# A change to a kernel

A Trainium2 kernel in raw Bass. Each change is traced through the code before it is run; then its result is given, and at the end why.

## The inputs

From the reference program:

~~~python
kernel_name = 'mk_sandwich_d2_jaxref_r8_494bf6'
~~~

The reference program's inputs, by name, type and shape:

~~~text
L0_attn_video: float32 [8, 512, 128]
L0_attn_Wq: float32 [128, 128]
L0_attn_bq: float32 [128]
L0_attn_Wk: float32 [128, 128]
L0_attn_bk: float32 [128]
L0_attn_Wv: float32 [128, 128]
L0_attn_bv: float32 [128]
L0_attn_Wo: float32 [128, 128]
L0_attn_bo: float32 [128]
L0_attn_proj: float32 [32, 8]
L0_attn_W1: float32 [512, 128]
L0_attn_b1: float32 [512]
L0_attn_W2: float32 [128, 512]
L0_attn_b2: float32 [128]
L0_attn_g2: float32 [128]
L0_attn_be2: float32 [128]
L0_attn_g3: float32 [128]
L0_attn_be3: float32 [128]
L0_ffn_in_proj_w: float32 [384, 128]
L0_ffn_in_proj_b: float32 [384]
L0_ffn_out_proj_w: float32 [128, 128]
L0_ffn_out_proj_b: float32 [128]
L0_ffn_gate_w: float32 [8, 128]
L0_ffn_gate_b: float32 [8]
L0_ffn_expert_w: float32 [8, 128, 128]
L0_ffn_expert_b: float32 [8, 128]
L0_ffn_ln1_w: float32 [128]
L0_ffn_ln1_b: float32 [128]
L0_ffn_ln2_w: float32 [128]
L0_ffn_ln2_b: float32 [128]
L1_attn_Wq: float32 [128, 128]
L1_attn_Wk: float32 [128, 128]
L1_attn_Wv: float32 [128, 128]
L1_attn_Wo: float32 [128, 128]
L1_attn_We: float32 [16, 128]
L1_ffn_gate_W: float32 [8, 128]
L1_ffn_w1_e: float32 [8, 128, 512]
L1_ffn_w3_e: float32 [8, 128, 512]
L1_ffn_w2_e: float32 [8, 512, 128]
L1_ffn_w1_s: float32 [8, 128, 64]
L1_ffn_w3_s: float32 [8, 128, 64]
L1_ffn_w2_s: float32 [8, 64, 128]
~~~

## The kernel

This version passes the check below. Parts that the changes do not touch are left out, as marked.

~~~python
from collections import namedtuple
from contextlib import ExitStack
import concourse.bass as bass
from concourse import mybir
F32 = mybir.dt.float32
F32R = mybir.dt.float32r
BF16 = mybir.dt.bfloat16
I32, U32 = mybir.dt.int32, mybir.dt.uint32
ALU = mybir.AluOpType
ACT = mybir.ActivationFunctionType
AXX = mybir.AxisListType.X
RMAX = bass.bass_isa.ReduceOp.max
# ... lines 13 to 17 left out
F = 512
FC = F // P
# ... lines 20 to 65 left out
def ln_apply(nc, ch, dst, src, mv, rstd):
    for t in range(T):
        ch.do(nc.vector.tensor_scalar(dst[:, t, :], src[:, t, :], mv[:, t, 0:1], rstd[:, t:t + 1],
                                      ALU.subtract, ALU.mult))
# ... lines 70 to 85 left out
def performer_layer(nc, X, Y, ident, w, consts, padded, room, front, later_loads):
    ctx = ExitStack()
    with ctx:
# ... lines 89 to 100 left out
        w1, w2 = sb("w1", [P, F]), sb("w2", [P, FC, D])
        bq, bk, bv, b1 = sb("bq", [P, 1]), sb("bk", [P, 1]), sb("bv", [P, 1]), sb("b1", [P, FC])
# ... lines 103 to 117 left out
        hT = [room.vaug[c // 2][:].rearrange("p s t j k -> p (s t j k)")[:, c % 2 * S:(c % 2 + 1) * S] for c in range(FC)]
# ... lines 119 to 147 left out
        uses, place = {"dve": [], "act": []}, {}
        for b in range(-2, B + 4):
            for who in uses:
                for name, late, n in IN_ROUND[who]:
                    if within(b - late):
                        for k in range(n):
                            place[name, b - late, k] = who, len(uses[who])
                            uses[who].append((name, b - late, k))
# ... lines 156 to 188 left out
        def _(pe):
            def claim(name, c, k=0):
                who, n = place[name, c, k]
                if n >= RB:
                    pe.wait_ge(*emptied(*uses[who][n - RB]))
# ... lines 194 to 250 left out
            def contexts(m):
                dst = held[FOR_CM]
                if m >= 2:
                    pe.wait_ge(h_ready, (m - 2) * FC + FOR_CM + 1)
# ... lines 255 to 297 left out
            def widen(e):
                pe.wait_ge(x1T_ready, e + 1)
                for c in range(FC):
# ... lines 301 to 309 left out
            def narrow(e):
                dst = held[FOR_W2]
                pe.wait_ge(h_ready, e * FC + FC)
                for t in range(T):
                    for c in range(FC):
                        last = nc.tensor.matmul(tile(dst, t), hT[c][:, t * P:(t + 1) * P], w2[:, c, :], start=c == 0, stop=c == FC - 1)
# ... lines 316 to 471 left out
        def _(dve):
# ... lines 473 to 511 left out
            def shift_keys(m):
# ... lines 513 to 516 left out
                for t in range(T):
                    if m and t == 0:
                        dve.wait_ge(cm_ps, m)
                    nc.vector.tensor_tensor(feat(kp[:, t, :]), feat(held[t][:]), each(ck[:, t, :], M), ALU.subtract).then_inc(kx_used, 1)
            def shift_queries(m, pair):
# ... lines 522 to 529 left out
                for t in (2 * pair, 2 * pair + 1):
                    if m and t == 0:
                        dve.wait_ge(qpT_ps, m * T)
                    nc.vector.tensor_tensor(feat(qp[:, t, :]), feat(bank("qx", m, t)[:]), each(cq[:, t, :], M), ALU.subtract).then_inc(qx_used, 1)
# ... lines 534 to 668 left out
        def _(act):
# ... lines 670 to 679 left out
            def keep_input(f):
# ... lines 681 to 683 left out
                nc.scalar.activation(yT[:], bank("yT", f)[:], ACT.Copy).then_inc(yT_ready, 1)
            def keep_projected(f):
# ... lines 686 to 696 left out
                nc.scalar.activation(v[f % 2][:], by_token(bank("v", f)), ACT.Copy).then_inc(v_ready, 1)
            def keep_lengths(f):
# ... lines 699 to 701 left out
                nc.scalar.activation(dgT[:], bank("dg", f)[0:64, :], ACT.Copy, scale=0.5 * DH ** -0.5).then_inc(dgT_ready, 1)
            def place_lengths(f):
# ... lines 704 to 707 left out
                nc.scalar.activation(dg[f % 2][:], bank("dgt", f)[:, 0:T * 64].rearrange("p (t k) -> p t k", t=T), ACT.Copy).then_inc(dg_ready, 1)
# ... lines 709 to 723 left out
            def keep_contexts(m):
                act.wait_ge(cx_ps, m + 1)
                nc.scalar.activation(cx[:], bank("cx", m)[:, 0:2 * P].rearrange("p (k m) -> p k m", k=2), ACT.Copy).then_inc(cx_ready, 1)
            def keep_x1(e):
                act.wait_ge(x1T_ps, e + 1)
                if e:
                    act.wait_ge(h_ps, e * FC)
                nc.scalar.activation(x1T[:], bank("x1T", e)[:], ACT.Copy).then_inc(x1T_ready, 1)
            def rectify(e):
                if e:
                    act.wait_ge(w2_ps, e)
                for c in range(FC):
                    act.wait_ge(h_ps, e * FC + c + 1)
# ... lines 737 to 825 left out
def attention_layer(nc, X, Y, ident, w, consts, causal, held, room=None):
# ... lines 827 to 851 left out
    with ctx:
# ... lines 853 to 873 left out
        cut, cutT = sb("cut", [P, 2, GH * T], F32 if causal else F32R), sb("cutT", [P, 32], F32 if causal else F32R)
# ... lines 875 to 927 left out
        spot = {use: (uses, n) for uses in (ring, side, lent) for n, use in enumerate(uses)}
        assert len(spot) == len(ring) + len(side) + len(lent) == B * (GH * NG * T + len(AT))
        def banks(name, b, k=0):
            uses, n = spot[name, b, k]
            return uses, n, lent_bank if uses is lent else side_bank if uses is side else s_bank
        def bank(name, b, k=0):
            uses, n, own = banks(name, b, k)
# ... lines 935 to 982 left out
        def on_pool(pool, ch):
# ... lines 984 to 1004 left out
            def halves_of(c, k):
# ... lines 1006 to 1008 left out
                if causal:
# ... lines 1010 to 1012 left out
                    ch.do(nc.gpsimd.tensor_tensor(qk[:, k], qk[:, k], first, ALU.subtract))
# ... lines 1014 to 1016 left out
                    nc.gpsimd.tensor_tensor(third, qk[:, k], second, ALU.subtract).then_inc(low_ready, 1)
# ... lines 1018 to 1020 left out
                nc.gpsimd.tensor_tensor(qk4[:, LOW[k]], qk[:, k], qk4[:, HIGH[k]].bitcast(F32), ALU.subtract).then_inc(low_ready, 1)
            def halves_of_context(c, k):
# ... lines 1023 to 1025 left out
                nc.gpsimd.tensor_tensor(c4[:, LOW[k]], cc[:, k], c4[:, HIGH[k]].bitcast(F32), ALU.subtract).then_inc(c_low, 1)
# ... lines 1027 to 1038 left out
        def on_vector(dve, ch):
# ... lines 1040 to 1080 left out
            def cut_guard(b, g, step):
                n = b * NG + g
                if causal:
# ... lines 1084 to 1086 left out
                    if step == 1:
# ... lines 1088 to 1091 left out
                        nc.vector.tensor_tensor(cut[:, 1], nm[:, g], rounded[:], ALU.subtract).then_inc(ml_ready, 1)
# ... lines 1093 to 1108 left out
                if step == 1:
                    dve.wait_ge(mh_ready, n + 1)
                    nc.vector.tensor_tensor(cut[:, 1], nm[:, g], cut[:, 0].bitcast(F32), ALU.subtract).then_inc(ml_ready, 1)
# ... lines 1112 to 1117 left out
        def on_scalar(act):
# ... lines 1119 to 1126 left out
            def keep_turned(c):
                act.wait_ge(yT_ps, c + 1)
                nc.scalar.activation(yT[:], bank("yT", c)[:], ACT.Copy).then_inc(yT_ready, 1)
            def keep_rotated(c):
                act.wait_ge(rT_ps, c + 1)
                nc.scalar.activation(rT[:], bank("rT", c)[:], ACT.Copy).then_inc(rT_ready, 1)
            def keep_projected(c, k):
# ... lines 1134 to 1139 left out
                else:
                    last = nc.scalar.activation(qk[:, k], src[:], ACT.Copy, scale=1.0 if k else SCALE)
                last.then_inc(qk_kept, 1)
            def keep_context(c):
# ... lines 1144 to 1146 left out
                for k, scale in ((0, 0.1), (1, 1.0)):
                    nc.scalar.activation(cc[:, k], bank("c", c)[0:CE, :], ACT.Copy, scale=scale).then_inc(c_kept, 1)
            def keep_values(c):
# ... lines 1150 to 1152 left out
                nc.scalar.activation(V[:, c % VR * T:(c % VR + 1) * T, :], by_token(bank("v", c)), ACT.Copy).then_inc(v_ready, 1)
            return ScalarSteps(normalise, keep_turned, keep_rotated, keep_projected, keep_context, keep_values)
        def on_tensor(pe):
            def vacated(name, b, k=0):
                uses, n, own = banks(name, b, k)
                if n < len(own):
                    return
                before, b, k = uses[n - len(own)]
# ... lines 1161 to 1428 left out
        def _(act):
# ... lines 1430 to 1436 left out
            def keep_out(b, hf):
# ... lines 1438 to 1440 left out
                nc.scalar.activation(oe[:, hf], o_bank[:], ACT.Copy).then_inc(kept, 1)
            def keep_heads(a, hf):
# ... lines 1443 to 1445 left out
                nc.scalar.activation(ot[:, hf], bank(f"o{hf}", a)[:], ACT.Copy).then_inc(ot_ready, 1)
            def keep_attended(a):
                act.wait_ge(oT_ps, a + 1)
                nc.scalar.activation(oT[:], bank("oT", a)[:], ACT.Copy).then_inc(oT_ready, 1)
            def keep_output(a):
                act.wait_ge(wo_ps, a + 1)
                nc.scalar.activation(r[:], by_token(bank("wo", a)), ACT.Copy).then_inc(r_ready, 1)
# ... lines 1453 to 1581 left out
def shift_logits(nc, ch, lg, red):
    ch.do(nc.vector.tensor_reduce(red[:, :, 0], lg[:], AXX, ALU.max))
    ch.sync()
    return nc.vector.tensor_tensor(lg[:], lg[:], each(red[:, :, 0], NE), ALU.subtract)
# ... lines 1586 to 1612 left out
def gate_tokens(nc, SRC, ident, w, consts, GATES, prefix, experts=None, halves=None, values=None):
    ctx = ExitStack()
    with ctx:
# ... lines 1616 to 1673 left out
        def _(act):
            with act.Fori(0, IT) as i:
                for L in lanes:
                    to = bass.ds((i * WIDE + L) * S, S)
                    act.wait_ge(yT_ps[L], i + 1)
                    nc.scalar.activation(yf[L][:], y_bank[L][:], ACT.Copy).then_inc(yf_ready[L], 1)
                    kept = halves[0][:, to] if halves else values[:, to]
                    nc.scalar.activation(kept, y_bank[L][:], ACT.Copy).then_inc(yT_kept[L], 1)
            if halves:
                for e in range(FIRST):
                    act.wait_ge(staged[e], 48)
                    nc.scalar.activation(high[:, e], stage[e][:], ACT.Copy).then_inc(high_ready, 1)
            else:
                act.wait_ge(lg_ready, 1)
                nc.scalar.activation(lg[:], lg[:], ACT.Exp).then_inc(e_ready, 1)
                with act.Fori(0, IT) as i:
                    for L in lanes:
                        act.wait_ge(gT_ps[L], i + 1)
                        nc.scalar.activation(gT[L][:], small[L][0:NE, :], ACT.Copy).then_inc(gT_ready[L], 1)
        @block.vector
        def _(dve):
            ch = Chain(dve, dve_steps, PER, passed)
            with dve.Fori(0, IT) as i:
                ch.start(i)
                tiles = [bass.ds((i * WIDE + L) * T, T) for L in lanes]
                if halves:
                    for L, last in enumerate(wide_stats(nc, ch, [SRC[:, tiles[L], :] for L in lanes], stats, mv)):
                        last.then_inc(var_ready[L], 1)
                    for L in lanes:
                        x = SRC[:, tiles[L], :]
                        dve.wait_ge(rstd_ready[L], i + 1)
                        for t in range(T):
                            last = nc.vector.tensor_scalar(y[L][:, t, :], x[:, t, :], mv[L][:, t, 0:1], rstd[L][:, t:t + 1],
                                                           ALU.subtract, ALU.mult)
# ... lines 1708 to 1710 left out
                    for L in lanes:
                        to = bass.ds((i * WIDE + L) * S, S)
                        dve.wait_ge(yT_kept[L], i + 1)
                        ch.do(nc.vector.tensor_tensor(halves[1][:, to], yf[L][:], halves[0][:, to].bitcast(F32), ALU.subtract))
# ... lines 1715 to 1727 left out
            if halves:
                for e in range(FIRST):
                    dve.wait_ge(high_ready, e + 1)
                    nc.vector.tensor_tensor(low[:, e], stage[e][:], high[:, e].bitcast(F32), ALU.subtract).then_inc(low_ready, 1)
# ... lines 1732 to 1787 left out
def mixture_layer(nc, X, Y, ident, weights, w, consts, front):
# ... lines 1789 to 1803 left out
    with ctx:
# ... lines 1805 to 1964 left out
        def _(dve):
# ... lines 1966 to 1968 left out
            def split_bias():
# ... lines 1970 to 1972 left out
                ch.do(nc.vector.tensor_tensor(ebr[64:128, :], eb[64:128, :], eb3[64:128, :], ALU.subtract))
# ... lines 1974 to 1976 left out
                ch.do(nc.vector.tensor_tensor(ebr[96:128, :], ebr[96:128, :], eb3[96:128, :], ALU.subtract))
                ch.sync()
                nc.vector.tensor_copy(eb3[96:128, :], ebr[96:128, :]).then_inc(eb_ready, 1)
            def gate(G, i):
# ... lines 1981 to 1990 left out
                if i == 3:
                    nc.vector.tensor_tensor(l, l, each(top, NE), ALU.subtract).then_inc(shifted, 1)
# ... lines 1993 to 2119 left out
        def _(act):
            def keep_turned(c):
                act.wait_ge(xT_ps, c + 1)
                nc.scalar.activation(xT[:, c], turned(c), ACT.Copy).then_inc(xT_ready, 1)
# ... lines 2124 to 2127 left out
            def weigh(b, t):
# ... lines 2129 to 2134 left out
                for k in range(AX):
                    e = DX + k
                    last = nc.scalar.activation(aw[b % 2][:, k, t, :], pb[n % BANKS][:, e * D:(e + 1) * D], ACT.Copy,
# ... lines 2138 to 2185 left out
def routed_layer(nc, X, ident, w, consts, out, padded):
    FRONT = 8
    NT, SEG, NONE = 23, B * S, 1 << 20
    G, GN = 2, B * T // 2
    DX = D + 2
    XR, YR, RING, LAG, WR = 5, 3, 4, 3, 3
    TILES = [("shared", b) for b in range(FRONT)] + [("routed", j) for j in range(NT)] + [("shared", b) for b in range(FRONT, B)]
    N = len(TILES)
    LOADS = [None] + list(range(NT)) + ([None] if FRONT < B else [])
    uses = [0 if k == "shared" and n < FRONT else n + 1 if k == "routed" else NT + 1 for k, n in TILES]
    last_use = {s: max(i for i in range(N) if uses[i] == s) for s in range(len(LOADS))}
    routed_before = lambda i: sum(1 for k, _ in TILES[:i] if k == "routed")
    M = N * FC
    ctx = ExitStack()
    with ctx:
# ... lines 2201 to 2213 left out
        upper, before, same, ones = (sb(n, [P, P], BF16) for n in ("upper", "before", "same", "ones"))
        ids, half = sb("ids", [P, B * T, 2]), sb("half", [P, T])
        YT, rows = sb("YT", [P, B * S]), sb("rows", [P, B * T, 2, DX])
        lg, tmp = sb("lg", [P, B * T, NE]), sb("tmp", [P, B * T, NE])
        hot, red = sb("hot", [P, 2, B * T, NE]), sb("red", [P, B * T, 2])
        mask, cbs = ([sb(f"{n}{g}", [P, P], BF16) for g in range(G)] for n in ("mask", "cbs"))
        rank, picked, slots = sb("rank", [P, GN, NE]), sb("picked", [P, B * T, 2]), sb("slots", [P, B * T, 2], U32)
        tot, over, nt, cum = sb("tot", [P, NE]), sb("over", [P, NE, NE]), sb("nt", [P, NE]), sb("cum", [P, NE])
        less, ej, sj, where = sb("less", [P, 2, NT, NE]), sb("ej", [P, NT]), sb("sj", [P, NT]), sb("where", [P, 2, NT], I32)
        raw = [sb(f"raw{k}", [P, 3, 512]) for k in range(2)]
        wh, wl = ([sb(f"{n}{k}", [P, 3, 512], F32R) for k in range(WR)] for n in ("wh", "wl"))
        silu = [sb(f"silu{k}", [P, S]) for k in range(2)]
        hf = [sb(f"hf{k}", [P, S]) for k in range(3)]
        hh, hl = ([sb(f"{n}{k}", [P, S], F32R) for k in range(RING)] for n in ("hh", "hl"))
        xh, xl = ([sb(f"{n}{k}", [P, S], F32R) for k in range(2)] for n in ("xh", "xl"))
        xin = [sb(f"xin{k}", [P, T, DX]) for k in range(XR)]
        dT = [sb(f"dT{k}", [P, S]) for k in range(2)]
        yo = [sb(f"yo{k}", [P, T, D]) for k in range(YR)]
        shared = sb("shared", [P, B * T, D])
        flat = rows[:].rearrange("p n k d -> p (n k d)")
        chosen = [flat[:, b * T * 2 * D:(b + 1) * T * 2 * D].rearrange("p (t k d) -> p t k d", t=T, k=2) for b in range(B)]
        stats, mv, rstd, nb = sb("stats", [P, 2, T, 6]), sb("mv", [P, 2 * B, T, 2]), sb("rstd", [P, 2 * B, T]), sb("nb", [P, 2 * B, T])
        first_loaded, tables_loaded, ids_loaded, half_ready = sem("first_loaded"), sem("tables_loaded"), sem("ids_loaded"), sem("half_ready")
        tables_ready, ones_ready, ids_ready = sem("tables_ready"), sem("ones_ready"), sem("ids_ready")
        dve_steps, passed = sem("dve_steps"), sem("passed")
        var_ready, rstd_ready, nb_ready, y_ready, copied = sem("var_ready"), sem("rstd_ready"), sem("nb_ready"), sem("y_ready"), sem("copied")
        flip_ps, yT_ready, logit_ps = sem("flip_ps"), sem("yT_ready"), sem("logit_ps")
        lg_ready, e_ready, mask_ready, gate_ready = sem("lg_ready"), sem("e_ready"), sem("mask_ready"), sem("gate_ready")
        cb_ps, cb_ready, rank_ps, slots_ready, where_ready = (sem(n) for n in ("cb_ps", "cb_ready", "rank_ps", "slots_ready", "where_ready"))
        scattered = sem("scattered")
        w_loaded, x_loaded, y_stored = [sem(f"w_loaded{k}") for k in range(2)], [sem(f"x_loaded{k}") for k in range(XR)], [sem(f"y_stored{k}") for k in range(XR)]
        wh_ready, wl_ready, in_ps, xh_ready, xl_ready = sem("wh_ready"), sem("wl_ready"), sem("in_ps"), sem("xh_ready"), sem("xl_ready")
        g_ps, u_ps, silu_ready, hf_ready, hh_ready, hl_ready, d_used = (sem(n) for n in ("g_ps", "u_ps", "silu_ready", "hf_ready", "hh_ready", "hl_ready", "d_used"))
        dT_ready, out_ps, yo_ready = sem("dT_ready"), sem("out_ps"), sem("yo_ready")
        chosen_loaded = [sem(f"chosen_loaded{b}") for b in range(B)]
        halfway, added, z_ready, done, out_stored = sem("halfway"), sem("added"), sem("z_ready"), sem("done"), sem("out_stored")
        first_loads = [(gw[:], w["gateT"]), (order[:], consts["order"])]
        table_loads = [(tables[:], consts["ranks"]), (marks[:], consts["marks"])]
        levels, tri, number, offset = marks[:, 0:NE], marks[:, NE:NE + 64], marks[:, NE + 64:NE + 64 + NT], marks[:, NE + 64 + NT:]
        nines = lambda ap: ap.rearrange("p (a e) -> p a e", e=NE)
        tile = lambda bank, t: bank[:, t * P:(t + 1) * P]
        bank_tiles = lambda bank: bank[:].rearrange("p (t d) -> p t d", t=T)
        is_routed = lambda i: TILES[i][0] == "routed"
        turning = lambda i: FC - 1 if TILES[i] == ("routed", 0) else 1
        RANKS, SHIFT, LATER, PER_STEP = 1, 7, 13, 2
        pace = lambda n: RANKS + 1 + 13 * n // 16
        ctx.callback(clear, nc, sems)
        block = ctx.enter_context(nc.Block())
        @block.sync
# ... lines 2263 to 2269 stand in the diff
                sp.dma_start(out[b].rearrange("(t p) d -> p t d", p=P), X[:, b * T:(b + 1) * T, :]).then_inc(out_stored, 16)
            for dst, src in first_loads:
                sp.dma_start(dst, src).then_inc(first_loaded, 16)
            load_weights(0, NE)
            sp.dma_start(ids[:], consts["ids"]).then_inc(ids_loaded, 16)
            for dst, src in table_loads:
                sp.dma_start(dst, src).then_inc(tables_loaded, 16)
            sp.wait_ge(where_ready, 1)
            for j in range(NT):
                expert = sp.value_load(where[0:1, 0, j:j + 1], min_val=0, max_val=NE - 1)
                load_weights(j + 1, expert)
                if j == 0:
                    sp.wait_ge(scattered, 16 * 2 * B * T)
                if j >= XR:
                    sp.wait_ge(y_stored[j % XR], 16 * T * (j // XR))
                row = sp.value_load(where[0:1, 1, j:j + 1], min_val=0, max_val=NE * SEG)
                sp.dma_start(xin[j % XR][:], xs[bass.ds(row, S), :].rearrange("(c p) d -> p c d", p=P)).then_inc(x_loaded[j % XR], 16)
            if FRONT < B:
                load_weights(NT + 1, NE)
            for k in range(XR):
                sp.wait_ge(y_stored[k], 16 * T * len(range(k, NT, XR)))
            for b in range(B):
                pairs = ys[b * 2 * S:(b + 1) * 2 * S, :].rearrange("(p t k) d -> p t k d", t=T, k=2)
                sp.dma_start(chosen[b], pairs).then_inc(chosen_loaded[b], 16)
            for b in range(B):
                store(b)
            sp.wait_ge(out_stored, B * 16)
        @block.tensor
        def _(pe):
            def turn(b):
                pe.wait_ge(y_ready, b + 1)
                if b > EARLY:
                    pe.wait_ge(yT_ready, b)
                for t in range(T):
                    last = nc.tensor.transpose(tile(flips[b], t), rows[:, b * T + t, 0, 0:D], ident[:])
                last.then_inc(flip_ps, 1)
            def score(b):
                pe.wait_ge(yT_ready, b + 1)
                if b == EARLY:
                    pe.wait_ge(slots_ready, 1)
                for t in range(T):
                    n = b * T + t
                    place = logits[n // GN][:, n % GN * NE:(n % GN + 1) * NE]
                    last = nc.tensor.matmul(place, YT[:, n * P:(n + 1) * P], gw[:], start=True, stop=True)
                last.then_inc(logit_ps, 1)
            def ranks(g):
                pe.wait_ge(mask_ready, g + 1)
                if g == 0:
                    pe.wait_ge(tables_ready, 3)
                    pe.wait_ge(ones_ready, 1)
                nc.tensor.matmul(t_in[:, g * 256:g * 256 + P], mask[g][:], ones[:], start=True, stop=True)
                place = t_in[:, g * 256 + P:g * 256 + 2 * P]
                nc.tensor.matmul(place, upper[:], mask[g][:], start=True, stop=False).then_inc(cb_ps, 1)
                pe.wait_ge(cb_ready, g + 1)
                last = nc.tensor.matmul(place, cbs[g][:], before[:], start=False, stop=g == 0)
                for earlier in range(g):
                    last = nc.tensor.matmul(place, cbs[earlier][:], same[:], start=False, stop=earlier == g - 1)
                if g == G - 1:
                    for k in range(G):
                        last = nc.tensor.matmul(t_in[:, 0:NE], cbs[k][:], same[:, 0:NE], start=k == 0, stop=k == G - 1)
                last.then_inc(rank_ps, 1)
            def both(s, k, c):
                return [h[s % WR][:, k, c * P:(c + 1) * P] for h in (wh, wl)]
# ... lines 2333 to 2340 stand in the diff
                    pe.wait_ge(silu_ready, m - 1)
                    pe.wait_ge(hf_ready, m - 1)
                tokens = (xh[i % 2][:], xl[i % 2][:])
                mm3(nc, g_bank[m % 2][:], both(uses[i], 0, c), tokens).then_inc(g_ps, 1)
                mm3(nc, u_bank[m % 2][:], both(uses[i], 1, c), tokens).then_inc(u_ps, 1)
            def down(m):
                i, c = m // FC, m % FC
                pe.wait_ge(hl_ready, m + 1)
                if c == 0:
                    if i == 0:
                        pe.wait_ge(lg_ready, 1)
                    elif i >= 2:
                        pe.wait_ge(dT_ready, i - 1)
                mm3(nc, d_bank[i % 2][:], both(uses[i], 2, c), (hh[m % RING][:], hl[m % RING][:]), start=c == 0, stop=c == FC - 1
                    ).then_inc(d_used, 1)
            def turn_in(i):
                j = TILES[i][1]
                pe.wait_ge(x_loaded[j % XR], 16 * (j // XR + 1))
                if j == 0:
                    pe.wait_ge(where_ready, 1)
                else:
                    pe.wait_ge(xl_ready, i)
                for t in range(T):
                    last = nc.tensor.transpose(tile(t_in, t), xin[j % XR][:, t, 0:D], ident[:])
                last.then_inc(in_ps, 1)
            def turn_out(i):
                pe.wait_ge(dT_ready, i + 1)
                if i >= 1:
                    pe.wait_ge(yo_ready, i)
                else:
                    pe.wait_ge(yT_ready, B)
                for t in range(T):
                    last = nc.tensor.transpose(tile(t_out, t), tile(dT[i % 2], t), ident[:])
                last.then_inc(out_ps, 1)
            turn(0)
            turn(1)
            pe.wait_ge(first_loaded, 16 * len(first_loads))
            for b in range(EARLY):
                if b + 2 < EARLY:
                    turn(b + 2)
                score(b)
            for m in range(M + LAG):
                i, c = m // FC, m % FC
                if m < M:
                    up(m)
                if m >= LAG:
                    down(m - LAG)
                if m == 0:
                    turn(EARLY)
                if m == RANKS:
                    ranks(0)
                if 2 <= m < 2 + EARLY - 1:
                    turn(EARLY + m - 1)
                if 3 <= m < 3 + EARLY:
                    score(EARLY + m - 3)
                if m == LATER:
                    ranks(1)
                if c == 0 and i >= 2:
                    turn_out(i - 2)
                if i + 1 < N and is_routed(i + 1) and c == turning(i + 1):
                    turn_in(i + 1)
            turn_out(N - 1)
        @block.scalar
        def _(act):
            def normalise(b):
                act.wait_ge(nb_ready, b + 1)
                for t in range(T):
                    last = nc.scalar.activation(rows[:, b * T + t, 0, 0:D], X[:, b * T + t, :], ACT.Identity, scale=rstd[:, b, t:t + 1],
                                                bias=nb[:, b, t:t + 1])
                last.then_inc(y_ready, 1)
# ... lines 2411 to 2421 stand in the diff
                nc.scalar.activation(part, part, ACT.Exp).then_inc(e_ready, 1)
            def token_high(i):
                kind, n = TILES[i]
                if i >= 2:
                    act.wait_ge(u_ps, FC * (i - 1))
                if kind == "routed":
                    act.wait_ge(in_ps, routed_before(i) + 1)
                    nc.scalar.activation(xh[i % 2][:], t_in[:], ACT.Copy).then_inc(xh_ready, 1)
                else:
                    act.wait_ge(yT_ready, n + 1)
                    nc.scalar.activation(xh[i % 2][:], YT[:, n * S:(n + 1) * S], ACT.Copy).then_inc(xh_ready, 1)
            def gated(m):
                act.wait_ge(g_ps, m + 1)
                if m >= 2:
                    act.wait_ge(hf_ready, m - 1)
                nc.scalar.activation(silu[m % 2][:], g_bank[m % 2][:], ACT.Silu).then_inc(silu_ready, 1)
            def high_half(m):
                act.wait_ge(hf_ready, m + 1)
                if m >= RING:
                    act.wait_ge(d_used, m - RING + 1)
                nc.scalar.activation(hh[m % RING][:], hf[m % 3][:], ACT.Copy).then_inc(hh_ready, 1)
            def finish(i):
                kind, n = TILES[i]
                act.wait_ge(out_ps, i + 1)
                if kind == "shared":
                    nc.scalar.activation(shared[:, n * T:(n + 1) * T, :], bank_tiles(t_out), ACT.Copy, scale=0.5 / NE).then_inc(yo_ready, 1)
                    return
                if n >= YR:
                    act.wait_ge(y_stored[(n - YR) % XR], 16 * T * ((n - YR) // XR + 1))
                for t in range(T):
                    last = nc.scalar.activation(yo[n % YR][:, t, :], tile(t_out, t), ACT.Copy, scale=xin[n % XR][:, t, D:D + 1])
                last.then_inc(yo_ready, 1)
            def settle(b):
                act.wait_ge(nb_ready, B + b + 1)
                for t in range(T):
                    last = nc.scalar.activation(chosen[b][:, t, 1, :], chosen[b][:, t, 0, :], ACT.Identity,
                                                scale=rstd[:, B + b, t:t + 1], bias=nb[:, B + b, t:t + 1])
                last.then_inc(z_ready, 1)
            normalise(0)
            normalise(1)
            for b in range(EARLY):
                keep(b)
                if b == 0:
                    token_high(0)
# ... lines 2466 to 2472 stand in the diff
                gated(m)
                if m >= 1:
                    high_half(m - 1)
                if m == 1:
                    keep(EARLY)
                if 3 <= m < EARLY + 2:
                    keep(EARLY + m - 2)
                if 1 <= m < EARLY:
                    normalise(EARLY + m)
                if m == SHIFT:
                    exponent(1)
                if c == 1 and i >= 2:
# ... lines 2485 to 2492 stand in the diff
            for b in range(B):
                settle(b)
        @block.gpsimd
        def _(pool):
            nc.gpsimd.memset(half[:], -0.5).then_inc(half_ready, 1)
            nc.gpsimd.memset(ones[:], 1.0).then_inc(ones_ready, 1)
            pool.wait_ge(half_ready, 1)
            def rsqrt(n):
                pool.wait_ge(var_ready, n + 1)
                nc.gpsimd.tensor_tensor(rstd[:, n], mv[:, n, :, 1], half[:], ALU.pow).then_inc(rstd_ready, 1)
# ... lines 2503 to 2511 stand in the diff
                pool.wait_ge(gate_ready, 2 * (g + 1))
                for n in range(g * GN, (g + 1) * GN):
                    pool.wait_ge(hf_ready, pace(n))
                    for k in range(2):
                        nc.gpsimd.indirect_dma_start(xs[:, :], bass.IndirectOffsetOnAxis(ap=slots[:, n, k:k + 1], axis=0),
                                                     rows[:, n, k, :], None).then_inc(scattered, 16)
                    if EARLY + 1 + n < B:
                        copy(EARLY + 1 + n)
                    if EARLY + 3 + n < B:
                        rsqrt(EARLY + 3 + n)
            def send(i):
                j = TILES[i][1]
                pool.wait_ge(yo_ready, i + 1)
                for t in range(T):
                    where_to = xin[j % XR][:, t, D + 1:D + 2].bitcast(U32)
                    nc.gpsimd.indirect_dma_start(ys[:, :], bass.IndirectOffsetOnAxis(ap=where_to, axis=0), yo[j % YR][:, t, :], None,
                                                 bounds_check=2 * B * S - 1, oob_is_err=False).then_inc(y_stored[j % XR], 16)
            def first_sum(b):
                pool.wait_ge(chosen_loaded[b], 16)
                pool.wait_ge(yo_ready, N)
                nc.gpsimd.tensor_tensor(chosen[b][:, :, 0, :], chosen[b][:, :, 0, :], shared[:, b * T:(b + 1) * T, :], ALU.add
                                        ).then_inc(halfway, 1)
            rsqrt(0)
# ... lines 2535 to 2541 stand in the diff
            pool.wait_ge(padded, 16 * PADS)
            pool.wait_ge(ids_ready, 1)
# ... lines 2544 to 2551 stand in the diff
                if is_routed(i):
                    send(i)
            first_sum(0)
            for b in range(B):
                if b + 1 < B:
                    first_sum(b + 1)
                rsqrt(B + b)
        @block.vector
        def _(dve):
            ch = Chain(dve, dve_steps, 0, passed)
            ch.start(0)
            def moments(n, src):
                for t in range(T):
                    last = nc.vector.bn_stats(stats[:, n % 2, t, :], src[:, t, :])
                ch.do(last)
                ch.sync()
                for t in range(T):
                    last = nc.vector.bn_aggr(mv[:, n, t, :], stats[:, n % 2, t, :])
                ch.do(last)
                ch.sync()
                nc.vector.tensor_scalar_add(mv[:, n, :, 1], mv[:, n, :, 1], EPS).then_inc(var_ready, 1)
            def offsets(n):
                dve.wait_ge(rstd_ready, n + 1)
                nc.vector.scalar_tensor_tensor(nb[:, n], mv[:, n, :, 0], -1.0, rstd[:, n], ALU.mult, ALU.mult).then_inc(nb_ready, 1)
            def gate(g):
                part = slice(g * GN, (g + 1) * GN)
                probs, left, best = lg[:, part, :], tmp[:, part, :], red[:, part, :]
                first, second = hot[:, 0, part, :], hot[:, 1, part, :]
                dve.wait_ge(e_ready, g + 1)
                ch.do(nc.vector.tensor_reduce(best[:, :, 1], probs, AXX, ALU.add))
                yield ch.sync()
                ch.do(nc.vector.reciprocal(best[:, :, 0], best[:, :, 1]))
                yield ch.sync()
                ch.do(nc.vector.tensor_tensor(probs, probs, each(best[:, :, 0], NE), ALU.mult))
                yield ch.sync()
                for k, (src, one) in enumerate(((probs, first), (left, second))):
                    ch.do(nc.vector.tensor_reduce(best[:, :, 0], src, AXX, ALU.max))
                    yield ch.sync()
                    ch.do(nc.vector.tensor_tensor(one, src, each(best[:, :, 0], NE), ALU.is_equal))
                    nc.vector.tensor_scalar_mul(rows[:, part, k, D], best[:, :, 0], 0.5).then_inc(gate_ready, 1)
                    yield ch.sync()
                    ch.do(nc.vector.tensor_tensor(one, one, bc(order[:], GN), ALU.mult))
                    yield ch.sync()
                    ch.do(nc.vector.tensor_reduce(best[:, :, 1], one, AXX, ALU.max))
                    yield ch.sync()
                    ch.do(nc.vector.tensor_tensor(one, one, each(best[:, :, 1], NE), ALU.is_equal))
                    yield ch.sync()
# ... lines 2599 to 2603 left out
            def shift(g):
# ... lines 2605 to 2609 left out
                nc.vector.tensor_tensor(lg[:, part, :], raw_logits, each(red[:, part, 0], NE), ALU.subtract).then_inc(lg_ready, 1)
# ... lines 2611 to 2613 left out
                nc.vector.tensor_copy(cbs[g][:], t_in[:, g * 256:g * 256 + P]).then_inc(cb_ready, 1)
                dve.wait_ge(rank_ps, g + 1)
                ranked = t_in[:, g * 256 + P:g * 256 + 2 * P].rearrange("p (n e) -> p n e", e=NE)
                ch.do(nc.vector.tensor_tensor(rank[:], ranked, bc(offset, GN), ALU.add))
                ch.sync()
                for k in range(2):
                    ch.do(nc.vector.tensor_tensor(tmp[:, part, :], rank[:], hot[:, k, part, :], ALU.mult))
                    ch.sync()
                    ch.do(nc.vector.tensor_reduce(picked[:, part, k], tmp[:, part, :], AXX, ALU.add))
                    ch.sync()
                nc.vector.tensor_copy(slots[:, part, :], picked[:, part, :]).then_inc(slots_ready, 1)
            def plan():
                dve.wait_ge(rank_ps, G)
                ch.do(nc.vector.tensor_copy(tot[:], t_in[:, 0:NE]))
                ch.sync()
                ch.do(nc.vector.tensor_tensor(over[:], each(tot[:], NE), bc(levels, NE), ALU.is_gt))
                ch.sync()
                ch.do(nc.vector.tensor_reduce(nt[:], over[:], AXX, ALU.add))
                ch.sync()
                ch.do(nc.vector.tensor_tensor(over[:], bc(nt[:], NE), nines(tri), ALU.mult))
                ch.sync()
                ch.do(nc.vector.tensor_reduce(cum[:], over[:], AXX, ALU.add))
                ch.sync()
                ch.do(nc.vector.tensor_tensor(less[:, 0], each(number, NE), bc(cum[:], NT), ALU.is_ge))
                ch.sync()
                ch.do(nc.vector.tensor_tensor(less[:, 1], less[:, 0], bc(nt[:], NT), ALU.mult))
                ch.do(nc.vector.tensor_reduce(ej[:], less[:, 0], AXX, ALU.add))
                ch.sync()
                ch.do(nc.vector.tensor_reduce(sj[:], less[:, 1], AXX, ALU.add))
                ch.do(nc.vector.tensor_scalar(where[:, 0, :], ej[:], float(NE - 1), None, ALU.min))
                ch.sync()
                ch.do(nc.vector.tensor_tensor(sj[:], number, sj[:], ALU.subtract))
                ch.sync()
                ch.do(nc.vector.tensor_scalar(sj[:], sj[:], float(S), None, ALU.mult))
                ch.sync()
                ch.do(nc.vector.scalar_tensor_tensor(ej[:], ej[:], float(SEG), sj[:], ALU.mult, ALU.add))
                ch.sync()
                nc.vector.tensor_scalar(where[:, 1, :], ej[:], float(NE * SEG), None, ALU.min).then_inc(where_ready, 1)
            def product(m):
                dve.wait_ge(silu_ready, m + 1)
                dve.wait_ge(u_ps, m + 1)
                if m >= 3:
                    dve.wait_ge(hh_ready, m - 2)
                    dve.wait_ge(hl_ready, m - 2)
                nc.vector.tensor_tensor(hf[m % 3][:], silu[m % 2][:], u_bank[m % 2][:], ALU.mult).then_inc(hf_ready, 1)
            def low_half(m):
                dve.wait_ge(hh_ready, m + 1)
# ... lines 2661 to 2666 stand in the diff
                if i >= 2:
                    dve.wait_ge(u_ps, FC * (i - 1))
                src = t_in[:] if kind == "routed" else YT[:, n * S:(n + 1) * S]
                nc.vector.tensor_tensor(xl[i % 2][:], src, xh[i % 2][:].bitcast(F32), ALU.subtract).then_inc(xl_ready, 1)
            def fetch(i):
                dve.wait_ge(d_used, FC * (i + 1))
                if i >= 2:
                    dve.wait_ge(out_ps, i - 1)
                nc.vector.tensor_copy(dT[i % 2][:], d_bank[i % 2][:]).then_inc(dT_ready, 1)
            def second_sum(b):
                dve.wait_ge(halfway, b + 1)
                pair = chosen[b]
                nc.vector.tensor_tensor(pair[:, :, 0, :], pair[:, :, 0, :], pair[:, :, 1, :], ALU.add).then_inc(added, 1)
                dve.wait_ge(added, b + 1)
            def residual(b):
                dve.wait_ge(z_ready, b + 1)
                x = X[:, b * T:(b + 1) * T, :]
                nc.vector.tensor_tensor(x, x, chosen[b][:, :, 1, :], ALU.add).then_inc(done, 1)
            def input_moments(b):
                moments(b, X[:, b * T:(b + 1) * T, :])
            input_moments(0)
            for b in range(EARLY + 1):
                input_moments(b + 1)
                offsets(b)
                if b == 0:
                    dve.wait_ge(ids_loaded, 16)
                    nc.vector.tensor_copy(rows[:, :, :, D + 1].bitcast(U32), ids[:]).then_inc(ids_ready, 1)
                if b == 1:
                    dve.wait_ge(tables_loaded, 16 * len(table_loads))
                    for k, dst in enumerate((upper, before, same)):
# ... lines 2697 to 2702 stand in the diff
                pass
            later = gate(1)
            for m in range(M):
                i, c = m // FC, m % FC
# ... lines 2707 to 2714 stand in the diff
                    if EARLY + 2 + m < B:
                        input_moments(EARLY + 2 + m)
                    offsets(EARLY + 1 + m)
                if m == RANKS:
                    place(0)
                if m == SHIFT:
                    shift(1)
                if m == LATER:
# ... lines 2723 to 2730 stand in the diff
            fetch(N - 1)
            second_sum(0)
            moments(B, chosen[0][:, :, 0, :])
            for b in range(B):
                if b + 1 < B:
                    second_sum(b + 1)
                    moments(B + b + 1, chosen[b + 1][:, :, 0, :])
                offsets(B + b)
                if b >= 1:
                    residual(b - 1)
            residual(B - 1)
def build(nc, dram, out):
    ctx = ExitStack()
    with ctx:
        X = ctx.enter_context(nc.sbuf_tensor("X", [P, B * T, D], F32))
        ident = ctx.enter_context(nc.sbuf_tensor("ident", [P, P], F32))
        x_loaded, padded = ctx.enter_context(nc.semaphore("x_loaded")), ctx.enter_context(nc.semaphore("padded"))
        consts = dict(dram, xs=nc.dram_tensor("sw_xs", [PADS * S, D + 2], F32, kind="Internal").ap())
        early = slice(0, LANES * T)
        x_dram = dram["video"].rearrange("b (t p) d -> p (b t) d", p=P)
        with nc.Block() as block:
            @block.sync
            def _(sp):
                sp.dma_start(ident[:], dram["ident"]).then_inc(x_loaded, 16)
                sp.dma_start(X[:, early, :], x_dram[:, early, :]).then_inc(x_loaded, 16)
                sp.wait_ge(x_loaded, 32)
        w = lambda prefix: {k[len(prefix):]: v for k, v in dram.items() if k.startswith(prefix)}
        with ExitStack() as held:
            buffers = Buffers(nc, held)
            Y = held.enter_context(nc.sbuf_tensor("Y", [P, B * T, D], F32))
            weights, weight_loads = mixture_weights(nc, held, w("L0_ffn_"), dram)
            first = attention_layer(nc, X, Y, ident, w("L0_ffn_"), dram, True, buffers)
            performer_layer(nc, X, Y, ident, w("L0_attn_"), consts, padded, buffers, next(first), [(dst, src, weights[6]) for dst, src in weight_loads])
            for _ in first:
                pass
            second = attention_layer(nc, X, None, ident, w("L1_attn_"), dram, False, buffers, (Y, weights[0]))
            mixture_layer(nc, X, Y, ident, weights, w("L0_ffn_"), dram, next(second))
            for _ in second:
                pass
        routed_layer(nc, X, ident, w("L1_ffn_"), consts, out, padded)
def layouts(i):
    import numpy as np
    i = {k: np.asarray(v) for k, v in i.items()}
    con = np.ascontiguousarray
    rows = lambda a: con(np.broadcast_to(a.reshape(1, -1), (P, a.size)))
    col = lambda a: con(a.reshape(-1, P).T)
    chunks = lambda a: con(a.reshape(-1, P, a.shape[-1]).transpose(1, 0, 2))
# ... lines 2778 to 2806 left out
    parts.append(np.concatenate([i[p + "w2_e"], i[p + "w2_s"].reshape(1, F, D)]).reshape(NE + 1, FC, P, D).transpose(0, 2, 1, 3).reshape(NE + 1, P, F))
# ... lines 2808 to 2845 left out
~~~

## The check

Each version is built for the chip and then run in the instruction-level simulator with its race detector on. The run must end, and the outputs must be finite and agree with the reference within bounds. A version can fail by a data race, a semaphore race, a deadlock, NaN or inf, wrong values, a read of memory that it has not written, or a refusal by the build. The simulator fills memory that was never written with NaN and refuses most reads of bytes that still belong to an earlier tile.

## Change 1, to the kernel above

~~~diff
--- before.py
+++ after.py
@@ -2263,7 +2263,7 @@
         def _(sp):
             def load_weights(s, expert):
                 if s >= 2:
-                    sp.wait_ge(wl_ready, s - 1)
+                    sp.wait_ge(wl_ready, 3 * (s - 1))
                 sp.dma_start(raw[s % 2][:], w["all"][expert]).then_inc(w_loaded[s % 2], 16)
             def store(b):
                 sp.wait_ge(done, b + 1)
@@ -2333,8 +2333,8 @@
             def up(m):
                 i, c = m // FC, m % FC
                 if c == 0:
-                    pe.wait_ge(wh_ready, uses[i] + 1)
-                    pe.wait_ge(wl_ready, uses[i] + 1)
+                    pe.wait_ge(wh_ready, 3 * (uses[i] + 1))
+                    pe.wait_ge(wl_ready, 3 * (uses[i] + 1))
                     pe.wait_ge(xh_ready, i + 1)
                     pe.wait_ge(xl_ready, i + 1)
                 if m >= 2:
@@ -2411,11 +2411,11 @@
             def keep(b):
                 act.wait_ge(flip_ps, b + 1)
                 nc.scalar.activation(YT[:, b * S:(b + 1) * S], flips[b][:], ACT.Copy).then_inc(yT_ready, 1)
-            def cut_high(s):
+            def cut_high(s, k):
                 act.wait_ge(w_loaded[s % 2], 16 * (s // 2 + 1))
                 if s >= WR:
                     act.wait_ge(d_used, FC * (last_use[s - WR] + 1))
-                nc.scalar.activation(wh[s % WR][:], raw[s % 2][:], ACT.Copy).then_inc(wh_ready, 1)
+                nc.scalar.activation(wh[s % WR][:, k], raw[s % 2][:, k], ACT.Copy).then_inc(wh_ready, 1)
             def exponent(g):
                 act.wait_ge(lg_ready, g + 1)
                 part = lg[:, g * GN:(g + 1) * GN, :]
@@ -2466,7 +2466,8 @@
                 if b + 2 <= EARLY:
                     normalise(b + 2)
                 if b == 1:
-                    cut_high(0)
+                    for k in range(3):
+                        cut_high(0, k)
             exponent(0)
             for m in range(M):
                 i, c = m // FC, m % FC
@@ -2485,8 +2486,8 @@
                     finish(i - 2)
                 if i + 1 < N and c == min(turning(i + 1) + 1, FC - 1):
                     token_high(i + 1)
-                if c == 0 and i + 1 < N and uses[i + 1] != uses[i]:
-                    cut_high(uses[i + 1])
+                if c < 3 and i + 1 < N and uses[i + 1] != uses[i]:
+                    cut_high(uses[i + 1], c)
             high_half(M - 1)
             finish(N - 2)
             finish(N - 1)
@@ -2503,9 +2504,6 @@
             def copy(b):
                 pool.wait_ge(y_ready, b + 1)
                 nc.gpsimd.tensor_copy(rows[:, b * T:(b + 1) * T, 1, 0:D], rows[:, b * T:(b + 1) * T, 0, 0:D]).then_inc(copied, 1)
-            def cut_low(s):
-                pool.wait_ge(wh_ready, s + 1)
-                nc.gpsimd.tensor_tensor(wl[s % WR][:], raw[s % 2][:], wh[s % WR][:].bitcast(F32), ALU.subtract).then_inc(wl_ready, 1)
             def scatter(g):
                 pool.wait_ge(slots_ready, g + 1)
                 pool.wait_ge(copied, (g + 1) * B // G)
@@ -2535,7 +2533,6 @@
             for b in range(EARLY):
                 rsqrt(b + 1)
                 copy(b)
-            cut_low(0)
             copy(EARLY)
             rsqrt(EARLY + 1)
             rsqrt(EARLY + 2)
@@ -2544,8 +2541,6 @@
             for g in range(G):
                 scatter(g)
             for i in range(FRONT - 1, N):
-                if i + 1 < N and uses[i + 1] != uses[i]:
-                    cut_low(uses[i + 1])
                 if i >= 2 and is_routed(i - 2):
                     send(i - 2)
             for i in (N - 2, N - 1):
@@ -2661,6 +2656,9 @@
                 if m >= RING:
                     dve.wait_ge(d_used, m - RING + 1)
                 nc.vector.tensor_tensor(hl[m % RING][:], hf[m % 3][:], hh[m % RING][:].bitcast(F32), ALU.subtract).then_inc(hl_ready, 1)
+            def cut_low(s, k):
+                dve.wait_ge(wh_ready, 3 * s + k + 1)
+                nc.vector.tensor_tensor(wl[s % WR][:, k], raw[s % 2][:, k], wh[s % WR][:, k].bitcast(F32), ALU.subtract).then_inc(wl_ready, 1)
             def token_low(i):
                 kind, n = TILES[i]
                 dve.wait_ge(xh_ready, i + 1)
@@ -2697,6 +2695,8 @@
                         nc.vector.tensor_copy(dst[:], tables[:, k, :]).then_inc(tables_ready, 1)
                 if b == 2:
                     token_low(0)
+                if b >= 2:
+                    cut_low(0, b - 2)
             shift(0)
             dve.wait_ge(first_loaded, 16 * len(first_loads))
             for _ in gate(0):
@@ -2707,8 +2707,12 @@
                 product(m)
                 for _ in range(PER_STEP if m > SHIFT else 0):
                     next(later, None)
+                if i + 1 < N and c == min(turning(i + 1) + 1, FC - 1):
+                    token_low(i + 1)
                 if m >= 1:
                     low_half(m - 1)
+                if c >= 1 and i + 1 < N and uses[i + 1] != uses[i]:
+                    cut_low(uses[i + 1], c - 1)
                 for _ in range(PER_STEP if m > SHIFT else 0):
                     next(later, None)
                 if m < EARLY - 1:
@@ -2723,8 +2727,6 @@
                     assert next(later, "none left") == "none left"
                     place(1)
                     plan()
-                if i + 1 < N and c == min(turning(i + 1) + 1, FC - 1):
-                    token_low(i + 1)
                 if c == 3 and i >= 1:
                     fetch(i - 1)
             low_half(M - 1)
~~~

### Trace

1. The hunks, in order.
 - SP `load_weights`: wait on `wl_ready` becomes `3 * (s - 1)`.
 - PE `up`: waits on `wh_ready` and `wl_ready` become `3 * (uses[i] + 1)`.
 - ACT `cut_high(s, k)`: copies `raw[s % 2][:, k]` to `wh[s % WR][:, k]`, one increment per k.
 - ACT prologue: three `cut_high(0, k)` at `b == 1`.
 - ACT main loop: `cut_high(uses[i + 1], c)` for c 0 to 2.
 - Pool: the definition of `cut_low`, `cut_low(0)` and the per-tile call go, each with its wait on `wh_ready`.
 - DVE: new `cut_low(s, k)`, waiting on `wh_ready >= 3 * s + k + 1`, writing `wl[s % WR][:, k]`.
 - DVE prologue: `cut_low(0, b - 2)` for `b >= 2`.
 - DVE main loop: `token_low(i + 1)` moves ahead of `low_half(m - 1)`; `cut_low(uses[i + 1], c - 1)` at c 1 to 3.

2. Constants. `mask` is [P, P] and holds GN * NE columns; `tri` has 64 = NE * NE columns, so NE = 8 and GN = 16. With `GN = B * T // 2`, B * T = 32; `YT[:, n * S:...]` goes with 512-column banks, so S = 512, T = 4, B = 8. `score(EARLY + m - 3)` for `3 <= m < 3 + EARLY` ends at 2 * EARLY - 1, which must be B - 1, so EARLY = 4. FC = 4, N = 31, `uses` is 0 for tiles 0 to 7, then 1 to 23. The DVE prologue runs b = 0 to 4, and `b - 2` gives k = 0, 1, 2: three pieces exactly.

3. Counts. Each slot now adds 3 to `wh_ready` and 3 to `wl_ready`. Load s = 2 waits for 3 (slot 0 cut), s = 3 for 6 (slots 0 and 1), s = 23 for 66 (slots 0 to 21). Tile 0 waits for 3, tile 8 for 6, tile 30 for 72 = 3 * 24. `cut_low(1, 2)` waits for 3 + 2 + 1 = 6. The increments come from a single engine per semaphore, in queue order. The counts agree.

4. Could `raw` be overwritten while still read? Load s reuses the bytes of slot s - 2. `wl_ready >= 3 * (s - 1)` implies that all three subtractions of slot s - 2 completed, and each waited for its own ACT copy. That closes the reuse for both readers.

5. Could a cut overwrite `wh` or `wl` still in use by the PE? For s = 3 the ACT waits for `d_used >= 4 * (7 + 1) = 32`, the end of tile 7. `cut_low(3, k)` follows `wh_ready`, hence that wait. The Trainium skill's TensorE page says matmuls complete in program order, so the earlier up products are also finished. Closed.

6. The operands of the new DVE instruction are SBUF tensors [P, 512], with an F32R output and a bitcast read of `wh`; this is the form of the Pool instruction it replaces, and VectorE may read and write SBUF. No tile is added, so no space changes.

7. The ACT prologue, first trips. At b = 0: `keep(0)`, `token_high(0)`, then `normalise(2)`, whose `act.wait_ge(nb_ready, b + 1)` asks for 3. At b = 1: `keep(1)`, then `if b + 2 <= EARLY: normalise(b + 2)`, which is `normalise(3)` since 3 <= 4; it asks for `nb_ready >= 4`. Only after it come the three `cut_high(0, k)`, the first source of `wh_ready`.

8. The DVE prologue. `input_moments(0)`, then:
 - b = 0: `input_moments(1)`, `offsets(0)`, `nb_ready` reaches 1.
 - b = 1: `offsets(1)`, `nb_ready` reaches 2; the tables are copied.
 - b = 2: `input_moments(3)`, `offsets(2)`, `nb_ready` reaches 3; `token_low(0)` waits for `xh_ready >= 1`, supplied by ACT at b = 0; then `cut_low(0, 0)` waits for `wh_ready >= 1`.
 - b = 3 would run `offsets(3)` and bring `nb_ready` to 4.

9. Can ACT give `wh_ready` 1 while the DVE stands at b = 2? ACT passes b = 0, since `normalise(2)` needs 3 and has 3. At b = 1 `normalise(3)` needs 4. The only line that increments `nb_ready` is in `offsets`, on the DVE, and the fourth call lies behind `cut_low(0, 0)`. `cut_high(0, 0)` lies behind `normalise(3)`. Each queue waits for the other: DVE on `wh_ready` 1 with 0, ACT on `nb_ready` 4 with 3.

10. Does anything escape that ring? A wait holds everything behind it on its engine's queue, and neither loop has a branch around it. In the old version the wait on `wh_ready` stood on the Pool queue, so DVE went on to `offsets(3)`. The ring does not depend on timing or DMA arrival. Pool can supply `rstd_ready` for batch 3 once the moments exist, but that does not advance the DVE past `cut_low(0, 0)`.

11. The remaining place is the main loop, were it reached. At i = 7, m = 28 ACT runs `cut_high(1, 0)`; DVE asks for it at m = 29. At m = 31 `token_low(8)` now precedes `low_half(30)`; it needs `turn_in(8)` on the PE, which follows `down(28)`, whose `hl_ready >= 29` came from `low_half(28)` at DVE m = 29. The scatters behind `x_loaded` pace on `hf_ready` of at most 2 + 13 * 31 // 16 = 27, already given by then. At tile 9, `up(36)` needs `wl_ready` 9, given at DVE m = 35 after `product(35)`. No ring forms there.

12. Weighing. Slot reuse and counts close, and the main loop's order closes. The prologue has a closed ring between DVE `cut_low(0, 0)` and ACT `normalise(3)`, certain on every schedule and met before any output is stored. The forecast is that the kernel stops there and the run never ends.

Verdict before the run: it deadlocks (chance of passing: 3 in 100).

### Result

The version deadlocked.

~~~text
DeadlockException: Deadlock detected!
simulate(): machine quiescent with 69 timeline(s) still parked — deadlock:
  core 0 I-17936: parked on SemWait { wait: SyncWait { sync_type: semaphore, id: 142, ant_name: Some("sw_where_ready"), wait_mode: sem_ge_imm, wait_value: Some(1), wait_reg: None }, receive_overhead_ns: 0 }
  core 0 I-18674: parked on SemWait { wait: SyncWait { sync_type: semaphore, id: 155, ant_name: Some("sw_y_ready"), wait_mode: sem_ge_imm, wait_value: Some(4), wait_reg: None }, receive_overhead_ns: 29 }
  core 0 I-20738: parked on SemWait { wait: SyncWait { sync_type: semaphore, id: 156, ant_name: Some("sw_nb_ready"), wait_mode: sem_ge_imm, wait_value: Some(4), wait_reg: None }, receive_overhead_ns: 8 }
[cut]
~~~

## Trying a fix

Step 9 found this ring: `sw_nb_ready` at 4 is `normalise(3)`, and `sw_y_ready` at 4 waits behind it. The cut list likely hides `wh_ready`. The repair must put `offsets(3)` before the first `cut_low(0, k)`; moving the DVE cuts leaves `normalise(3)` free of the weight load.

~~~diff
--- before.py
+++ after.py
@@ -2696,6 +2696,6 @@
                 if b == 2:
                     token_low(0)
-                if b >= 2:
-                    cut_low(0, b - 2)
+            for k in range(3):
+                cut_low(0, k)
             shift(0)
             dve.wait_ge(first_loaded, 16 * len(first_loads))
~~~

All five `offsets` calls now precede the cuts, so `nb_ready` reaches 5, ACT passes `normalise(3)` and `normalise(4)`, and `wh_ready` reaches 3. The three subtractions still give `wl_ready` 3 before `up(0)` and the load of slot 2 need it. No count or space changes. The main loop never ran, so a ring or race there could still show; its printed waits point backwards, and the left-out bodies carry the rest of the risk. Chance of passing: 88 in 100.

The patched version passed the check.

The pass confirms that with `offsets(3)` ahead of the first cut the ring is gone, and that the main loop, which the failing run never reached, hides no second fault in the simulator; the patched version was not run on a chip. It cures the fault and keeps every piece of the change. It gives up only the interleaving of slot 0's cuts with the last prologue trips. Cutting from `b == 3` would also follow `offsets(3)`; no run tested that. The word "must" in the paragraph before the patch is too strict: by the printed code, placing the three `cut_high(0, k)` ahead of `normalise(3)` on ScalarE's queue would open the same ring; no run tested that either.

## Why change 1 failed

A wait holds everything behind it on its engine's queue, so an increment that the other engine needs first has to stand ahead of that wait. The rule comes from the code's program order, and the Trainium skill's PSUM page supports it: the ScalarE and VectorE queues are strict FIFO. Before the change GpSimd's queue held the wait for `wh_ready`, which left VectorE free to go on to `offsets(3)`. A chip would hang too; not run.

The trace in hindsight. The forecast was right. Step 9 decided it, on the values in steps 7 and 8. Recounted: 3 * 24 = 72 for the last tile, 3 * 22 = 66 for the last load, and a pace of 2 + 25 = 27. Step 11 named no second fault; the patched version keeps that main loop, so its pass agrees there in the simulator. The printed part of the message shows ScalarE's half of the ring; VectorE's wait on `wh_ready` is read from the code. The lines of the ring are all printed; the definition of `EARLY` is not, and step 2 infers its value from printed bounds.

To carry over. When a step that waits on another engine moves onto a queue that also feeds that engine, list what the other engine must receive from that queue, directly or through a third engine, before it gives the awaited increment, and check that each of those increments stands ahead of the moved wait.
